# A change to a kernel

A Trainium2 kernel in raw Bass. Each change is traced through the code before it is run; then its result is given, and at the end why.

## The inputs

From the reference program:

~~~python
kernel_name = 'mk_audio_tower_d1_tok_audfeat512_r4_6028d5'
~~~

The reference program's inputs, by name, type and shape:

~~~text
x: float32 [8, 375, 128]
L0_tok_W: float32 [128, 640]
L0_tok_b: float32 [128]
L0_tok_gamma: float32 [128]
L0_tok_beta: float32 [128]
L0_attn_in_proj_w: float32 [512, 128]
L0_attn_x_proj_w: float32 [33, 256]
L0_attn_dt_w: float32 [256, 1]
L0_attn_dt_b: float32 [256]
L0_attn_conv_w: float32 [256, 1, 3]
L0_attn_conv_b: float32 [256]
L0_attn_A_log: float32 [256, 16]
L0_attn_D_param: float32 [256]
L0_attn_out_w: float32 [128, 256]
L0_attn_ln_g: float32 [256]
L0_attn_ln_b: float32 [256]
L0_ffn_w1: float32 [64, 128, 256]
L0_ffn_b1: float32 [64, 256]
L0_ffn_w2: float32 [64, 256, 128]
L0_ffn_b2: float32 [64, 128]
L0_ffn_router_w: float32 [128, 64]
L0_ffn_router_b: float32 [64]
~~~

## The kernel

This version passes the check below. Parts that the changes do not touch are left out, as marked.

~~~python
from contextlib import ExitStack
import numpy as np
import concourse.bass as bass
from concourse import mybir
F32 = mybir.dt.float32
F16 = mybir.dt.float16
BF16 = mybir.dt.bfloat16
ALU = mybir.AluOpType
ACT = mybir.ActivationFunctionType
AX = mybir.AxisListType
P = 128
SEQS, FRAMES, DIM = 8, 375, 128
TAPS = 5
T = FRAMES - TAPS + 1
TOKENS = SEQS * T
INNER, HALVES = 256, 2
STATES = 16
EXPERTS, HIDDEN, TOPK = 64, 256, 42
EPS = 1e-5
BIAS = 32
# ... lines 21 to 31 left out
BLOCKS = GROUP * HIDDEN // P
# ... lines 33 to 45 left out
def done(turn):
    return turn + 1 + BIAS
def build(nc, x, tok_w, tok_b, gamma, beta, in_w, xproj_w, dt_w, dt_b, conv_w, conv_b, a_log, d_par,
          out_w, ln_g, ln_b, w1, b1, w2, b2, router_w, router_b, out):
    with ExitStack() as kept:
        def keep(name, shape, dt=F32):
            return kept.enter_context(nc.sbuf_tensor(name, shape, dt))
        hT = keep("hT", [P, TOKENS])
        ident = keep("ident", [P, P])
        ones_ln = keep("ones_ln", [P, P])
# ... lines 56 to 71 left out
        with ExitStack() as for_tower:
            def keep_for_tower(name, shape):
                return for_tower.enter_context(nc.sbuf_tensor(name, shape, F32))
# ... lines 75 to 112 left out
    for at, num in enumerate(nums):
# ... lines 114 to 117 left out
def front(nc, kept, hT, ident, ones_ln, x, tok_w, tok_b, gamma, beta, later_loads):
    sems = []
    with ExitStack() as ctx:
        ctx.callback(clear, nc, sems)
        def sb(name, shape, dt=F32):
            return ctx.enter_context(nc.sbuf_tensor(name, shape, dt))
        def sem(name):
            sems.append(ctx.enter_context(nc.semaphore(name)))
            return sems[-1]
# ... lines 127 to 138 left out
        x_in = [sem(f"x_in{i}") for i in range(4)]
# ... lines 140 to 151 left out
        block = ctx.enter_context(nc.Block())
        @block.sync
        def _(sp):
            sp.dma_start(wrow[:], tok_w).then_inc(w_in, 16)
            for i, (a, z) in enumerate(load_tiles):
                sp.dma_start(rows[:, a:z, :], x_rows[a * P:z * P, :].rearrange("(n p) d -> p n d", p=P)
                             ).then_inc(x_in[i], 16)
            sp.dma_start(rows[0:LAST_ROWS, ROW_TILES - 1, :], x_rows[(ROW_TILES - 1) * P:ROWS, :]).then_inc(x_in[3], 16)
            for i, v in enumerate((tok_b, gamma, beta)):
                sp.dma_start(vecs[:, i:i + 1], v).then_inc(vecs_in, 16)
            for dst, src, into in later_loads:
                sp.dma_start(dst, src).then_inc(into, 16)
        @block.gpsimd
        def _(pool):
            pool.memset(ident[:], 0.0).then_inc(zeroed, 1)
            pool.wait_ge(zeroed, 1)
            pool.affine_select(out=ident[:], in_=ident[:], compare_op=ALU.not_equal, fill=1.0, base=0,
                               pattern=[[-1, P]], channel_multiplier=1).then_inc(ident_ready, 1)
            pool.memset(ones_ln[:], 1.0 / DIM).then_inc(ones_ready, 1)
        @block.tensor
        def _(pe):
# ... lines 173 to 201 left out
        def _(act):
# ... lines 203 to 213 left out
            for b in range(SEQS):
                act.wait_ge(conv_ready, b + 1)
                act.activation(hT[:, b * T:(b + 1) * T], conv[b % 4][:, 0:T], ACT.Identity,
                               bias=vecs[:, 0:1]).then_inc(y_ready, 1)
# ... lines 218 to 223 left out
            for b in range(SEQS):
                act.wait_ge(scaled, b + 1)
                act.activation(hT[:, b * T:(b + 1) * T], hT[:, b * T:(b + 1) * T], ACT.Relu,
                               bias=vecs[:, 2:3]).then_inc(normed, 1)
        @block.vector
        def _(dve):
            for b in range(SEQS):
                dve.wait_ge(y_ready, b + 1)
                dve.bn_stats(stats[:, b, :], hT[:, b * T:(b + 1) * T]).then_inc(stats_ready, 1)
            dve.wait_ge(stats_ready, SEQS)
            dve.bn_aggr(mv[:], stats[:].rearrange("p b s -> p (b s)")).then_inc(moments_ready, 1)
            dve.wait_ge(moments_ready, 1)
            dve.tensor_scalar(veps[:], mv[:, 1:2], EPS, None, ALU.add).then_inc(veps_ready, 1)
            dve.wait_ge(r0_squared, 1)
            dve.wait_ge(veps_ready, 1)
            dve.tensor_tensor(newton[:], r0sq[:], veps[:], ALU.mult).then_inc(newton_ready, 1)
            dve.wait_ge(newton_ready, 1)
            dve.tensor_scalar(newton[:], newton[:], -0.5, 1.5, ALU.mult, ALU.add).then_inc(newton_ready, 1)
            dve.wait_ge(newton_ready, 2)
            dve.tensor_tensor(rstd[:], newton[:], r0[:], ALU.mult).then_inc(rstd_ready, 1)
            dve.wait_ge(rstd_ready, 1)
            dve.wait_ge(vecs_in, 48)
            dve.tensor_tensor(gain[:], rstd[:], vecs[:, 1:2], ALU.mult).then_inc(gain_ready, 1)
            dve.wait_ge(gain_ready, 1)
            for b in range(SEQS):
                s = hT[:, b * T:(b + 1) * T]
                dve.tensor_scalar(s, s, mv[:, 0:1], gain[:, 0:1], ALU.subtract, ALU.mult).then_inc(scaled, 1)
def tower(nc, hT, ident, ones_ln, x_hi, x_lo, comb, weights, tower_in):
    sems = []
    with ExitStack() as ctx:
        ctx.callback(clear, nc, sems)
        def sb(name, shape, dt=F32):
            return ctx.enter_context(nc.sbuf_tensor(name, shape, dt))
        def bank(name, shape=(P, 512)):
            return ctx.enter_context(nc.psum_tensor(name, list(shape), F32))
        in_rows, xp_rows, out_rows, a_raw, taps, vec, dt_row, rw, rb = (
            weights[n] for n in ("in_rows", "xp_rows", "out_rows", "a_raw", "taps", "vec", "dt_row", "rw", "rb"))
        tap_rows = sb("tap_rows", [P, 3, HALVES, DIM])
        in_T = sb("in_T", [P, 3, HALVES, P])
        z_T = sb("z_T", [P, HALVES, P])
        xp_T = sb("xp_T", [P, HALVES, P])
# ... lines 265 to 267 left out
        a_capped = sb("a_capped", [P, HALVES, STATES])
        a_exp = sb("a_exp", [P, HALVES, STATES])
        a_neg = sb("a_neg", [P, HALVES, STATES])
        ones_row = sb("ones_row", [1, P])
        rw_half = sb("rw_half", [P, EXPERTS])
        ones_inner = sb("ones_inner", [P, P])
        pick_raw = sb("pick_raw", [P, 2 * STATES])
# ... lines 275 to 281 stand in the diff
        dt_quad = [sb(f"dt_quad{i}", [P, HALVES, T]) for i in range(2)]
        xc = [sb(f"xc{i}", [P, HALVES, T]) for i in range(2)]
        zg = [sb(f"zg{i}", [P, HALVES, T]) for i in range(2)]
        bc = [sb(f"bc{i}", [P, T], BF16) for i in range(2)]
        delta = [sb(f"delta{i}", [P, HALVES, T]) for i in range(2)]
# ... lines 287 to 293 stand in the diff
        yb, yz, cen2, sq2, yn = (sb(n, [P, HALVES, T]) for n in ("yb", "yz", "cen2", "sq2", "yn"))
        rs2, cen3, sq3, rs3, xn3 = (sb(n, [P, T]) for n in ("rs2", "cen3", "sq3", "rs3", "xn3"))
        eps, two = sb("eps", [P, 1]), sb("two", [P, 1])
        shift = [sb(f"shift{i}", [P, 1]) for i in range(2)]
        lnv, r0, r0sq, newton = (
            {i: sb(f"{n}{i}", [P, T]) for i in (1, 2, 3)} for n in ("lnv", "r0_", "r0sq", "newton"))
        top, ssum, srec, wsum, wrec = (sb(n, [P, 3]) for n in ("top", "ssum", "srec", "wsum", "wrec"))
        lg, ex, ew, wm = (sb(n, [P, 3, EXPERTS]) for n in ("lg", "ex", "ew", "wm"))
# ... lines 302 to 312 stand in the diff
        xp_zeroed, inner_ready, row_ready, pick_zeroed, pick_made, pick_ready = (
            sem(n) for n in ("xp_zeroed", "inner_ready", "row_ready", "pick_zeroed", "pick_made", "pick_ready"))
        tap_rows_ready, rw_ready = sem("tap_rows_ready"), sem("rw_ready")
        eps_ready, waited = sem("eps_ready"), sem("waited")
        zero_ready, a_capped_ready, a_exp_ready, a_neg_ready = (
            sem(n) for n in ("zero_ready", "a_capped_ready", "a_exp_ready", "a_neg_ready"))
        in_flipped, xp_flipped, out_flipped = sem("in_flipped"), sem("xp_flipped"), sem("out_flipped")
# ... lines 320 to 331 stand in the diff
            "cen1_ready", "rs1_ready", "xn1_ready", "rest_ready", "series_done", "delta_ready", "bx_ready", "scan_done",
            "y_ready2", "cen2_ready", "rs2_ready", "h_ready", "cen3_ready", "rs3_ready", "xn3_ready",
            "xlo_ready", "top_ready", "lg_ready", "ssum_ready", "srec_ready", "nsrec_ready", "qn_ready",
            "low_found", "low_dropped", "wm_ready", "wsum_ready", "wrec_ready", "bc_ready", "cw_ready", "comb_ready",
            *(f"vr_ready{i}" for i in (1, 2, 3)))}
# ... lines 337 to 343 stand in the diff
            return ap.unsqueeze(1).broadcast_to([P, HALVES, T])
        def over_experts(ap):
            return ap.unsqueeze(2).broadcast_to([P, 3, EXPERTS])
        NS = STATES
# ... lines 348 to 350 left out
        def rsqrt_scalar(act, i, b, var):
            act.wait_ge(ev[f"var{i}"], done(b))
            act.wait_ge(ev[f"rs{i}_ready"], done(b - 1))
            act.activation(lnv[i][:], var, ACT.Ln, bias=eps[:]).then_inc(ev[f"ln_taken{i}"], 1)
            act.wait_ge(ev[f"ln_taken{i}"], done(b))
            act.activation(r0[i][:], lnv[i][:], ACT.Exp, scale=-0.5).then_inc(ev[f"r0_ready{i}"], 1)
            act.wait_ge(ev[f"r0_ready{i}"], done(b))
            act.activation(r0sq[i][:], r0[i][:], ACT.Square).then_inc(ev[f"r0_squared{i}"], 1)
        def rsqrt_vector(dve, i, b, var, rs):
            dve.wait_ge(ev[f"r0_squared{i}"], done(b))
            dve.scalar_tensor_tensor(out=newton[i][:], in0=var, scalar=EPS, in1=r0sq[i][:],
                                     op0=ALU.add, op1=ALU.mult).then_inc(ev[f"vr_ready{i}"], 1)
            dve.wait_ge(ev[f"vr_ready{i}"], done(b))
            dve.scalar_tensor_tensor(out=rs[:], in0=newton[i][:], scalar=-3.0, in1=r0[i][:],
# ... lines 365 to 373 stand in the diff
            "x_high": 23, "x_low": 30, "top": 21, "exp": 18, "probs": 22, "exp_again": 20, "drop1": 24,
            "drop2": 24, "drop3": 25, "weights": 26, "comb_flip": 23, "comb_high": 28, "comb_low": 31,
        }
        def pre_tensor(pe, b, at):
# ... lines 378 to 410 stand in the diff
            if at == WHEN["sq1"]:
# ... lines 412 to 448 stand in the diff
                act.activation(dt_rec[:], dt_exp[:], ACT.Ln, bias=two[:]).then_inc(ev["dtln_ready"], 1)
                act.wait_ge(ev["dtln_ready"], done(b))
                act.activation(dt_rec[:], dt_rec[:], ACT.Exp, scale=-1.0).then_inc(ev["dtrec_ready"], 1)
            if at == WHEN["dt_squares"]:
                act.wait_ge(ev["dts_ready"], done(b))
                act.activation(dt_s2[:], dt_s[:], ACT.Square).then_inc(ev["dts2_ready"], 1)
                act.wait_ge(ev["dts2_ready"], done(b))
                for i in range(2):
                    last = act.activation(dt_quad[i][:], dt_s2[:], ACT.Square, bias=shift[i][:])
                last.then_inc(ev["dtquad_ready"], 1)
        def pre_vector(dve, b, at):
            q = parity(b)
            b = turn(b)
# ... lines 462 to 474 stand in the diff
                                  ).then_inc(ev["bc_ready"], 1)
            for i, before in enumerate((dt_s, dt_quad[0])):
                if at == WHEN[f"series{i + 1}"]:
                    if i == 0:
                        dve.wait_ge(ev["dtquad_ready"], done(b))
                    else:
                        dve.wait_ge(ev["series_done"], done(2 * b))
                    dve.scalar_tensor_tensor(out=dt_quad[i][:], in0=dt_quad[i][:], scalar=FACTORS[i][1], in1=before[:],
                                             op0=ALU.add, op1=ALU.mult).then_inc(ev["series_done"], 1)
            if at == WHEN["delta"]:
                dve.wait_ge(ev["series_done"], done(2 * b + 1))
                dve.wait_ge(ev["dA_ready"], done(NS * (b - 1) - 1))
                dve.wait_ge(ev["dx_ready"], done(b - 2))
                dve.scalar_tensor_tensor(out=delta[q][:], in0=dt_quad[1][:], scalar=LEADING, in1=dt_pos[:],
                                         op0=ALU.mult, op1=ALU.add).then_inc(ev["delta_ready"], 1)
        def make_norm1(eng, b):
            b = turn(b)
            eng.wait_ge(ev["rs1_ready"], done(b))
            eng.wait_ge(ev["z_ready"], done(2 * b - 1))
            eng.tensor_tensor(xn1[:, 1:T + 1], cen1[:], rs1[:], ALU.mult).then_inc(ev["xn1_ready"], 1)
        def make_norm3(eng, b):
# ... lines 496 to 499 left out
            eng.tensor_tensor(xn3[:], cen3[:], rs3[:], ALU.mult).then_inc(ev["xn3_ready"], 1)
        def make_dt_s(eng, b):
            b = turn(b)
            eng.wait_ge(ev["dtrec_ready"], done(b))
            eng.tensor_tensor(dt_s[:], dt_exp[:], dt_rec[:], ALU.mult).then_inc(ev["dts_ready"], 1)
        def make_dx(eng, b):
            q = parity(b)
            b = turn(b)
            eng.wait_ge(ev["delta_ready"], done(b))
            eng.wait_ge(ev["bx_ready"], done(NS * (b - 1) - 1))
            eng.tensor_tensor(dx[q][:], delta[q][:], xc[q][:], ALU.mult).then_inc(ev["dx_ready"], 1)
        def make_gate(eng, b):
# ... lines 512 to 514 left out
            eng.tensor_tensor(yz[:], yb[:], zg[q][:], ALU.mult).then_inc(ev["gated"], 1)
        def make_norm2(eng, b):
            b = turn(b)
            eng.wait_ge(ev["rs2_ready"], done(b))
            eng.tensor_tensor(yn[:], cen2[:], over_halves(rs2[:]), ALU.mult).then_inc(ev["yn_ready"], 1)
# ... lines 520 to 540 left out
            if at == WHEN["rsqrt3_vector"]:
                make_norm3(dve, b)
        def cast_states(pe, b, s):
# ... lines 544 to 555 stand in the diff
                pe.wait_ge(ev["y_ready2"], done(turn(b) - 1))
            pe.wait_ge(ev["hc_ready"], done(n))
            for h in range(HALVES):
                last = pe.matmul(ysum[h][:, 0:T], ident[:], hc[s % DEEP][:, h, :], start=(s == 0), stop=(s == NS - 1))
            last.then_inc(ev["summed"], 1)
            if s == NS - 1:
                pe.wait_ge(ev["summed"], done(n))
                pe.sem_inc(ev["ysum_ready"], 1)
        def scan_tensor(pe, b, s, following, previous, beside):
# ... lines 565 to 571 left out
            elif previous:
                sum_states(pe, previous, s - LAG + NS)
            beside(1)
        def decays(act, b, s):
            q, n = parity(b), NS * turn(b) + s
            if s == 0:
                act.wait_ge(ev["delta_ready"], done(turn(b)))
            act.wait_ge(ev["scan_done"], done(n - DEEP))
# ... lines 580 to 595 stand in the diff
                decays(act, following, s + AHEAD - NS)
            beside(0)
            beside(1)
        def scan_vector(dve, b, s, following, previous, beside):
            q, n = parity(b), NS * turn(b) + s
# ... lines 601 to 621 stand in the diff
            beside(1)
        def post_tensor(pe, b, at):
            b = turn(b)
# ... lines 625 to 630 left out
            if at == WHEN["var2"]:
                pe.wait_ge(ev["sq2_ready"], done(b))
# ... lines 633 to 640 left out
            if at == WHEN["mean3"]:
                pe.wait_ge(ev["h_ready"], done(b))
                pe.matmul(post[:, 0:T], ones_ln[:], tokens(hT, b), start=True, stop=True).then_inc(ev["mean3"], 1)
            if at == WHEN["var3"]:
                pe.wait_ge(ev["sq3_ready"], done(b))
                pe.matmul(post[:, 0:T], ones_ln[:], sq3[:], start=True, stop=True).then_inc(ev["var3"], 1)
# ... lines 647 to 657 left out
        def post_scalar(act, b, at):
            b = turn(b)
            if at == WHEN["sq2"]:
                act.wait_ge(ev["cen2_ready"], done(b))
                act.activation(sq2[:], cen2[:], ACT.Square).then_inc(ev["sq2_ready"], 1)
            if at == WHEN["rsqrt2_scalar"]:
                rsqrt_scalar(act, 2, b, post[:, 0:T])
            if at == WHEN["sq3"]:
                act.wait_ge(ev["cen3_ready"], done(b))
                act.activation(sq3[:], cen3[:], ACT.Square).then_inc(ev["sq3_ready"], 1)
            if at == WHEN["rsqrt3_scalar"]:
                rsqrt_scalar(act, 3, b, post[:, 0:T])
            if at == WHEN["x_high"]:
                act.wait_ge(ev["xn3_ready"], done(b))
                act.activation(tokens(x_hi, b), xn3[:], ACT.Copy, scale=-0.5 * XSCALE).then_inc(ev["xhi_ready"], 1)
            if at == WHEN["exp"]:
                act.wait_ge(ev["lg_ready"], done(b))
                act.activation(ex[:], lg[:], ACT.Exp).then_inc(ev["ex_ready"], 1)
# ... lines 676 to 680 left out
            if at == WHEN["comb_high"]:
                act.wait_ge(ev["comb_flipped"], done(b))
                act.activation(tokens(comb, b), post[:, 0:T], ACT.Copy, scale=CSCALE).then_inc(ev["comb_hi_ready"], 1)
        def post_vector(dve, b, at):
# ... lines 685 to 743 left out
            if at == WHEN["weights"]:
                dve.wait_ge(ev["low_dropped"], done(ROUNDS * b + ROUNDS - 1))
                dve.scalar_tensor_tensor(out=wm[:], in0=qn[:, :, 0:EXPERTS], scalar=-2.0, in1=ew[:],
                                         op0=ALU.is_gt, op1=ALU.mult).then_inc(ev["wm_ready"], 1)
                dve.wait_ge(ev["wm_ready"], done(b))
                dve.tensor_reduce(wsum[:], wm[:], AX.X, ALU.add).then_inc(ev["wsum_ready"], 1)
# ... lines 750 to 756 left out
            if at == WHEN["comb_low"]:
                dve.wait_ge(ev["comb_hi_ready"], done(b))
                low = tokens(comb, b, parts=slice(EXPERTS, P))
                dve.scalar_tensor_tensor(out=low, in0=post[EXPERTS:P, 0:T], scalar=CSCALE, in1=low,
                                         op0=ALU.mult, op1=ALU.subtract).then_inc(ev["comb_ready"], 1)
# ... lines 762 to 768 left out
        def turn(b):
            return b[0]
        def parity(b):
            return b[1]
        def steps(eng, pre_stage, scan_stage, post_stage, b, with_pre=True, with_post=True):
            t, q = b
            following = (t + 1, 1 - q) if with_pre else None
# ... lines 776 to 783 left out
        def alone(eng, stage, b, first=0, last=2 * STATES - 1):
            for at in range(first, last + 1):
                stage(eng, b, at)
        def run(eng, pre_stage, scan_stage, post_stage, first=0):
# ... lines 788 to 790 left out
            if pre_alone:
                alone(eng, pre_alone, (0, 0), first=first)
            if scan_stage is scan_tensor:
# ... lines 794 to 800 stand in the diff
            with eng.Fori(0, SEQS // 2 - 1) as i:
                steps(eng, pre_stage, scan_stage, post_stage, (2 * i + 1, 1))
                steps(eng, pre_stage, scan_stage, post_stage, (2 * i + 2, 0))
            steps(eng, pre_stage, scan_stage, post_stage, (SEQS - 1, 1), with_pre=False)
            if scan_stage is scan_tensor:
                for s in range(NS - LAG, NS):
                    sum_states(eng, (SEQS - 1, 1), s)
            if post_alone:
                alone(eng, post_alone, (SEQS - 1, 1))
# ... lines 810 to 817 stand in the diff
            pool.memset(ones_inner[:], 1.0 / INNER).then_inc(inner_ready, 1)
            pool.memset(ones_row[:], 1.0).then_inc(row_ready, 1)
            pool.memset(pick_raw[:], 0.0).then_inc(pick_zeroed, 1)
            for i in range(3):
                pool.wait_ge(pick_zeroed if i == 0 else pick_made, max(i, 1))
                pool.affine_select(out=pick_raw[:], in_=pick_raw[:], compare_op=ALU.not_equal, fill=1.0,
                                   base=-32 * (i + 1), pattern=[[-1, 2 * STATES]], channel_multiplier=1
                                   ).then_inc(pick_made, 1)
            pool.wait_ge(pick_made, 3)
            pool.tensor_copy(pick[:], pick_raw[:]).then_inc(pick_ready, 1)
# ... lines 828 to 831 left out
            pool.memset(xn1[:, 0:1], 0.0).then_inc(zero_ready, 1)
            pool.memset(xn1[:, T + 1:T + 2], 0.0).then_inc(zero_ready, 1)
# ... lines 834 to 836 left out
        @block.tensor
        def _(pe):
            start(pe, pe_events)
            pe.wait_ge(tower_in, TOWER_IN)
            alone(pe, pre_tensor, (0, 0), last=WHEN["mean1"])
            pe.wait_ge(tap_rows_ready, 1)
            for i in range(3):
# ... lines 844 to 854 stand in the diff
            last.then_inc(out_flipped, 1)
            alone(pe, pre_tensor, (0, 0), first=WHEN["mean1"] + 1, last=WHEN["var1"])
            pe.wait_ge(out_copied, 1)
            for h in range(HALVES):
                last = pe.matmul(post[:, 2 * P:2 * P + 1], out_T[:, h, :], vec[:, 4, h:h + 1], start=(h == 0), stop=(h == 1))
# ... lines 860 to 868 left out
            run(pe, pre_tensor, scan_tensor, post_tensor, first=WHEN["var1"] + 1)
        @block.scalar
        def _(act):
            start(act, act_events)
            act.wait_ge(tower_in, TOWER_IN)
            act.wait_ge(a_capped_ready, 1)
            act.activation(a_exp[:], a_capped[:], ACT.Exp).then_inc(a_exp_ready, 1)
            alone(act, pre_scalar, (0, 0), last=WHEN["sq1"])
            act.wait_ge(in_flipped, 1)
# ... lines 878 to 884 stand in the diff
            act.wait_ge(eps_ready, 4)
            run(act, pre_scalar, scan_scalar, post_scalar, first=WHEN["sq1"] + 1)
        @block.vector
        def _(dve):
            start(dve, dve_events)
            dve.wait_ge(tower_in, TOWER_IN)
            for i in range(3):
                for h in range(HALVES):
                    last = dve.tensor_scalar(tap_rows[:, i, h, :], in_rows[:, h, :], taps[:, h, i:i + 1], None, ALU.mult)
# ... lines 894 to 897 left out
            dve.tensor_scalar(a_neg[:], a_exp[:], -1.0, None, ALU.mult).then_inc(a_neg_ready, 1)
            dve.tensor_scalar(rw_half[:], rw[:], -0.5, None, ALU.mult).then_inc(rw_ready, 1)
            dve.memset(xp_T[:], 0.0).then_inc(xp_zeroed, 1)
# ... lines 901 to 909 stand in the diff
            dve.wait_ge(out_copied, 1)
            for h in range(HALVES):
                last = dve.tensor_scalar(out_gT[:, h, :], out_T[:, h, :], vec[:, 3, h:h + 1], -0.5, ALU.mult, ALU.mult)
# ... lines 913 to 916 left out
            dve.wait_ge(zero_ready, 2 + DEEP)
            run(dve, pre_vector, scan_vector, post_vector, first=WHEN["center1"] + 1)
def experts(nc, hT, ident, x_hi, x_lo, comb, early, first_in, w1, w2, out):
    sems = []
    with ExitStack() as ctx:
        ctx.callback(clear, nc, sems)
        def sb(name, shape, dt=F32):
            return ctx.enter_context(nc.sbuf_tensor(name, shape, dt))
        def bank(name):
            return ctx.enter_context(nc.psum_tensor(name, [P, 512], F32))
# ... lines 927 to 943 left out
        def sem(name):
            sems.append(ctx.enter_context(nc.semaphore(name)))
            return sems[-1]
        stage_in = [sem(f"stage{i}_in") for i in range(2)]
        split_hi, split_lo = [sem(f"split{i}_hi") for i in range(2)], sem("split_lo")
        sel_zeroed, sel_made, sel_ready = sem("sel_zeroed"), sem("sel_made"), sem("sel_ready")
        b2_hi_ready, b2_ready = sem("b2_hi_ready"), sem("b2_ready")
        up_ready = [sem(f"up{h}_ready") for h in range(HALVES)]
        cast_ready, gelu_done, m_ready = sem("cast_ready"), sem("gelu_done"), sem("m_ready")
        hi_ready, down_done = sem("hi_ready"), sem("down_done")
        lo_ready = {"dve": sem("dve_lo_ready"), "pool": sem("pool_lo_ready")}
        o_ready, o_flipped, rows_ready, stored = (
            sem("o_ready"), sem("o_flipped"), sem("rows_ready"), sem("stored"))
# ... lines 957 to 963 left out
        def tokens(buf, b):
            return buf[:, bass.ds(b * T, T)]
# ... lines 966 to 1022 left out
        def gelu(act, b, grp, j):
            n = EXPERTS * b + GROUP * grp + j
            act.wait_ge(m_ready, done(n - 2))
            for h in range(HALVES):
                act.wait_ge(up_ready[h], done(n))
                act.activation(g[j % 2][:, h, :], up_bank[j % 2][h][:, 0:T], ACT.Gelu, scale=1 / (XSCALE * WSCALE),
                               bias=b1_T[:, bass.ds(BLOCKS * grp + HALVES * j + h, 1)]).then_inc(gelu_done, 1)
# ... lines 1030 to 1107 left out
        def sequence(eng, group, b, first=False, end=False, between=None):
            for u in range(2):
                group(eng, b, u, u, first, False, end, between)
            with eng.Fori(1, GROUPS // 2 - 1) as pair:
                for u in range(2):
                    group(eng, b, 2 * pair + u, u, first, False, end)
            for u in range(2):
                group(eng, b, GROUPS - 2 + u, u, first, u == 1, end)
        block = ctx.enter_context(nc.Block())
        @block.sync
        def _(sp):
            sp.sem_inc(stored, BIAS)
            def load(g, layer, i):
                sp.wait_ge(split_lo, SPLITS * g + 2 * layer + i - 1)
                sp.dma_start(*weight_load(stage, w1, w2, g, layer, i)).then_inc(stage_in[i], 16)
            for i in range(2):
                load(0, 1, i)
            with sp.Fori(1, GROUPS) as g:
                for layer in range(LAYERS):
                    for i in range(2):
                        load(g, layer, i)
            rows = out.rearrange("b t d -> (b t) d")
            with sp.Fori(0, SEQS) as b:
                sp.wait_ge(rows_ready, done(b))
                sp.dma_start(rows[bass.ds(b * T, 2 * P), :].rearrange("(n p) d -> p n d", p=P), o_rows[:, 0:2, :]
                             ).then_inc(stored, 16)
                sp.dma_start(rows[bass.ds(b * T + 2 * P, T - 2 * P), :], o_rows[0:T - 2 * P, 2, :]).then_inc(stored, 16)
            sp.wait_ge(stored, 16 * STORES * SEQS + BIAS)
        @block.gpsimd
        def _(pool):
            pool.sem_inc(lo_ready["pool"], BIAS)
            pool.memset(sel_raw[:], 0.0).then_inc(sel_zeroed, 1)
            for i in range(2):
                pool.wait_ge(sel_zeroed if i == 0 else sel_made, 1)
                pool.affine_select(out=sel_raw[:], in_=sel_raw[:], compare_op=ALU.not_equal, fill=SELSCALE,
                                   base=-(EXPERTS - 1) - EXPERTS * i, pattern=[[1, EXPERTS]], channel_multiplier=1
                                   ).then_inc(sel_made, 1)
            pool.wait_ge(sel_made, 2)
            UNITS = P // GROUP
            for a, z in ((0, GROUP), (GROUP, EXPERTS)):
                pool.tensor_copy(sel[:, a * UNITS:z * UNITS].rearrange("p (e r) -> p e r", r=UNITS),
                                 sel_raw[:, a:z].unsqueeze(2).broadcast_to([P, z - a, UNITS])).then_inc(sel_ready, 1)
            sequence(pool, gpsimd_group, 0, first=True)
            with pool.Fori(1, SEQS - 1) as b:
                sequence(pool, gpsimd_group, b)
            sequence(pool, gpsimd_group, SEQS - 1, end=True)
        @block.tensor
        def _(pe):
            for s in (*up_ready, cast_ready, down_done, o_flipped):
                pe.sem_inc(s, BIAS)
            pe.wait_ge(sel_ready, 1)
            pe.wait_ge(b2_ready, 1)
            spread(pe, 0, 0, 0)
            pe.wait_ge(split_lo, 2)
            for j in range(LAG):
                up(pe, 0, 0, j)
            sequence(pe, tensor_group, 0, first=True)
            with pe.Fori(1, SEQS - 1) as b:
                sequence(pe, tensor_group, b, between=lambda: turn_back(pe, b - 1))
            sequence(pe, tensor_group, SEQS - 1, end=True, between=lambda: turn_back(pe, SEQS - 2))
            turn_back(pe, SEQS - 1)
        @block.scalar
        def _(act):
            def copy_rows(b):
                act.wait_ge(o_flipped, done(b))
                act.wait_ge(stored, 16 * STORES * b + BIAS)
                act.copy(o_rows[:, 0:2, :], turned[:, 0:2 * P].rearrange("p (n d) -> p n d", d=P))
                act.copy(o_rows[0:T - 2 * P, 2, :], turned[0:T - 2 * P, 2 * P:3 * P]).then_inc(rows_ready, 1)
            for s in (gelu_done, hi_ready, rows_ready):
                act.sem_inc(s, BIAS)
            act.wait_ge(first_in, FIRST_IN)
            for i in range(2):
                split_high(act, 0, 0, i)
            act.copy(b2_hi[:], b2_in[:]).then_inc(b2_hi_ready, 1)
            act.preload_act_table_set("gelu_and_others")
            sequence(act, scalar_group, 0, first=True)
            with act.Fori(1, SEQS - 1) as b:
                sequence(act, scalar_group, b, between=lambda: copy_rows(b - 1))
            sequence(act, scalar_group, SEQS - 1, end=True, between=lambda: copy_rows(SEQS - 2))
            copy_rows(SEQS - 1)
        @block.vector
        def _(dve):
            def add_up(b):
                dve.wait_ge(down_done, done(EXPERTS * b + EXPERTS - 1))
                dve.wait_ge(o_flipped, done(b - 1))
                dve.scalar_tensor_tensor(out=o_T[:], in0=y[:, 0:T], scalar=1 / CSCALE, in1=tokens(hT, b),
                                         op0=ALU.mult, op1=ALU.add).then_inc(o_ready, 1)
            for s in (m_ready, lo_ready["dve"], o_ready):
                dve.sem_inc(s, BIAS)
            dve.wait_ge(first_in, FIRST_IN)
            for i in range(2):
                split_low(dve, 0, 0, i)
            dve.wait_ge(b2_hi_ready, 1)
            dve.tensor_tensor(b2_lo[:], b2_in[:], b2_hi[:], ALU.subtract).then_inc(b2_ready, 1)
            sequence(dve, vector_group, 0, first=True)
            with dve.Fori(1, SEQS - 1) as b:
                sequence(dve, vector_group, b, between=lambda: add_up(b - 1))
            sequence(dve, vector_group, SEQS - 1, end=True, between=lambda: add_up(SEQS - 2))
            add_up(SEQS - 1)
# ... lines 1207 to 1232 left out
~~~

## The check

Each version is built for the chip and then run in the instruction-level simulator with its race detector on. The run must end, and the outputs must be finite and agree with the reference within bounds. A version can fail by a data race, a semaphore race, a deadlock, NaN or inf, wrong values, a read of memory that it has not written, or a refusal by the build. The simulator fills memory that was never written with NaN and refuses most reads of bytes that still belong to an earlier tile.

## Change 1, to the kernel above

~~~diff
--- before.py
+++ after.py
@@ -275,7 +275,8 @@
         pick = sb("pick", [P, 2 * STATES], BF16)
         cen1, sq1, rs1 = (sb(n, [P, T]) for n in ("cen1", "sq1", "rs1"))
         xn1 = sb("xn1", [P, T + 2])
-        d_row = sb("d_row", [1, T])
+        dbc = sb("dbc", [64, T])
+        raw = sb("raw", [P, 2 * HALVES, T])
         rest = sb("rest", [P, T])
         dt_pos, dt_abs, dt_exp, dt_rec, dt_s, dt_s2 = (
             sb(n, [P, HALVES, T]) for n in ("dt_pos", "dt_abs", "dt_exp", "dt_rec", "dt_s", "dt_s2"))
@@ -287,7 +288,6 @@
         dx = [sb(f"dx{i}", [P, HALVES, T]) for i in range(2)]
         DEEP, CAST_AHEAD, AHEAD, LAG = 4, 2, 2, 2
         dA = [sb(f"dA{i}", [P, HALVES, T]) for i in range(DEEP)]
-        bx = [sb(f"bx{i}", [P, HALVES, T]) for i in range(2)]
         hs = [sb(f"hs{i}", [P, HALVES, T]) for i in range(DEEP)]
         cs = [sb(f"cs{i}", [P, T]) for i in range(DEEP)]
         hc = [sb(f"hc{i}", [P, HALVES, T]) for i in range(DEEP)]
@@ -302,11 +302,13 @@
         qn = sb("qn", [P, 3, QCOLS])
         low8 = sb("low8", [P, 3, 8])
         cw = sb("cw", [P, 3, 2, EXPERTS])
-        bank_b = [bank(f"bank_b{i}") for i in range(2)]
-        bank_c = bank("bank_c")
+        pair = [bank(f"pair{i}", (P, 2 * 512)) for i in range(2)]
         ysum = [bank(f"ysum{i}") for i in range(HALVES)]
-        pre = [bank(f"pre{i}") for i in range(2)]
+        pre = bank("pre")
         post = bank("post")
+        c_rows = [nc.dram_tensor(f"c_rows{i}", (STATES, T), F32).ap() for i in range(2)]
+        def scan_in(i):
+            return pair[i][:, 512 - T:512 + T]
         def sem(name):
             sems.append(ctx.enter_context(nc.semaphore(name)))
             return sems[-1]
@@ -320,12 +322,12 @@
         in_copied, xp_copied, out_copied = sem("in_copied"), sem("xp_copied"), sem("out_copied")
         bias_summed, bias_ready = sem("bias_summed"), sem("bias_ready")
         pe_events = {n: sem(n) for n in (
-            "mean1", "var1", "xin_ready", "z_ready", "dbc_ready", "dt_ready", "b_cast", "c_cast",
+            "mean1", "var1", "xin_ready", "z_ready", "dbc_ready", "dt_ready", "b_cast",
             "summed", "ysum_ready", "mean2", "var2", "proj_ready", "mean3", "var3", "logits_ready",
             "comb_flipped")}
         act_events = {n: sem(n) for n in (
-            "sq1_ready", "xc_ready", "zg_ready", "drow_ready", "dtabs_ready", "dtexp_ready", "dtln_ready",
-            "dtrec_ready", "dts2_ready", "dtquad_ready", "dA_ready", "c_copied", "sq2_ready", "sq3_ready", "xhi_ready", "ex_ready",
+            "sq1_ready", "raw_ready", "xc_ready", "zg_ready", "drow_ready", "dtabs_ready", "dtexp_ready", "dtln_ready",
+            "dtrec_ready", "dts2_ready", "dtquad_ready", "dA_ready", "sq2_ready", "sq3_ready", "xhi_ready", "ex_ready",
             "ew_ready", "comb_hi_ready", "bc_hi_ready", "bc_mid_ready",
             *(f"{n}{i}" for n in ("ln_taken", "r0_ready", "r0_squared") for i in (1, 2, 3)))}
         dve_events = {n: sem(n) for n in (
@@ -337,7 +339,8 @@
         pool_events = {n: sem(n) for n in (
             "dts_ready", "dx_ready", "hc_ready",
             "gated", "yn_ready")}
-        ev = {**pe_events, **act_events, **dve_events, **pool_events}
+        sp_events = {n: sem(n) for n in ("c_stored", "c_in")}
+        ev = {**pe_events, **act_events, **dve_events, **pool_events, **sp_events}
         def tokens(buf, b, at=0, n=T, parts=slice(0, P)):
             return buf[parts, bass.ds(b * T + at, n)]
         def over_halves(ap):
@@ -365,9 +368,10 @@
                                      op0=ALU.add, op1=ALU.mult).then_inc(ev[f"rs{i}_ready"], 1)
         WHEN = {
             "mean1": 0, "center1": 2, "sq1": 5, "var1": 4, "rsqrt1_scalar": 7, "rsqrt1_vector": 9,
-            "norm1": 8, "x_in": 10, "silu": 12, "z_in": 11, "dbc": 15, "b_c_high": 16, "b_c_rest": 20,
-            "dt": 18, "b_c_mid": 21, "b_c_low": 29, "dt_abs": 20, "dt_exp": 20, "dt_rec": 20, "dt_s": 22,
-            "dt_squares": 22, "series1": 27, "series2": 28, "delta": 29, "dx": 27,
+            "norm1": 8, "x_in0": 9, "x_in1": 11, "z_in0": 13, "z_in1": 14, "raw0": 10, "raw1": 12, "raw2": 13, "raw3": 14,
+            "silu": 15, "dbc": 17, "b_c_high": 18, "b_c_rest": 20,
+            "dt0": 20, "dt1": 21, "b_c_mid": 22, "b_c_low": 29, "dt_abs0": 20, "dt_abs1": 21, "dt_exp": 22, "dt_rec": 22, "dt_s": 24,
+            "dt_squares": 24, "series1": 27, "series2": 28, "delta": 29, "dx": 27,
             "sum_up": 4, "gate": 3, "mean2": 6, "center2": 8, "sq2": 9, "var2": 9, "rsqrt2_scalar": 10,
             "rsqrt2_vector": 10, "norm2": 10, "out_proj": 11, "residual": 14, "mean3": 12, "center3": 15,
             "sq3": 13, "var3": 13, "rsqrt3_scalar": 14, "rsqrt3_vector": 19, "norm3": 17, "logits": 17,
@@ -378,33 +382,38 @@
             q = parity(b)
             b = turn(b)
             if at == WHEN["mean1"]:
-                pe.wait_ge(ev["dtabs_ready"], done(b - 1))
-                pe.matmul(pre[0][:, 0:T], ones_ln[:], tokens(hT, b), start=True, stop=True).then_inc(ev["mean1"], 1)
+                pe.wait_ge(ev["dtabs_ready"], done(2 * b - 1))
+                pe.matmul(pre[:, 0:T], ones_ln[:], tokens(hT, b), start=True, stop=True).then_inc(ev["mean1"], 1)
             if at == WHEN["var1"]:
                 pe.wait_ge(ev["sq1_ready"], done(b))
-                pe.matmul(pre[1][:, 0:T], ones_ln[:], sq1[:], start=True, stop=True).then_inc(ev["var1"], 1)
-            if at == WHEN["x_in"]:
-                pe.wait_ge(ev["xn1_ready"], done(b))
+                pe.matmul(pre[:, 0:T], ones_ln[:], sq1[:], start=True, stop=True).then_inc(ev["var1"], 1)
+            for h in range(HALVES):
+                if at == WHEN[f"x_in{h}"]:
+                    if h == 0:
+                        pe.wait_ge(ev["xn1_ready"], done(b))
+                    else:
+                        pe.wait_ge(ev["raw_ready"], done(4 * b))
+                    for i in range(3):
+                        last = pe.matmul(pre[:, 0:T], in_T[:, i, h, :], xn1[:, i:i + T], start=(i == 0), stop=(i == 2))
+                    last.then_inc(ev["xin_ready"], 1)
+            for h in range(HALVES):
+                if at == WHEN[f"z_in{h}"]:
+                    pe.wait_ge(ev["raw_ready"], done(4 * b + 1 + h))
+                    pe.matmul(pre[:, 0:T], z_T[:, h, :], xn1[:, 1:T + 1], start=True, stop=True).then_inc(ev["z_ready"], 1)
+            if at == WHEN["dbc"]:
+                pe.wait_ge(ev["xc_ready"], done(b))
                 for h in range(HALVES):
-                    for i in range(3):
-                        last = pe.matmul(pre[h][:, 0:T], in_T[:, i, h, :], xn1[:, i:i + T], start=(i == 0), stop=(i == 2))
-                    last.then_inc(ev["xin_ready"], 1)
-            if at == WHEN["z_in"]:
-                for h in range(HALVES):
-                    pe.wait_ge(ev["xc_ready"], done(2 * b + h))
-                    pe.matmul(pre[h][:, 0:T], z_T[:, h, :], xn1[:, 1:T + 1], start=True, stop=True
-                              ).then_inc(ev["z_ready"], 1)
-            if at == WHEN["dbc"]:
-                pe.wait_ge(ev["zg_ready"], done(b))
-                for h in range(HALVES):
-                    last = pe.matmul(pre[0][:, 0:T], xp_T[:, h, :], xc[q][:, h, :], start=(h == 0), stop=(h == 1))
+                    last = pe.matmul(pre[:, 0:T], xp_T[:, h, :], xc[q][:, h, :], start=(h == 0), stop=(h == 1))
                 last.then_inc(ev["dbc_ready"], 1)
-            if at == WHEN["dt"]:
-                pe.wait_ge(ev["drow_ready"], done(b))
-                pe.wait_ge(ev["rest_ready"], done(b))
-                for h in range(HALVES):
-                    last = pe.matmul(pre[h][:, 0:T], dt_row[0:1, h * P:(h + 1) * P], d_row[0:1, :], start=True, stop=True)
-                last.then_inc(ev["dt_ready"], 1)
+            for h in range(HALVES):
+                if at == WHEN[f"dt{h}"]:
+                    if h == 0:
+                        pe.wait_ge(ev["drow_ready"], done(b))
+                        pe.wait_ge(ev["rest_ready"], done(b))
+                    else:
+                        pe.wait_ge(ev["dtabs_ready"], done(2 * b))
+                    pe.matmul(pre[:, 0:T], dt_row[0:1, h * P:(h + 1) * P], dbc[0:1, :], start=True, stop=True
+                              ).then_inc(ev["dt_ready"], 1)
         def pre_scalar(act, b, at):
             q = parity(b)
             b = turn(b)
@@ -412,37 +421,46 @@
                 act.wait_ge(ev["cen1_ready"], done(b))
                 act.activation(sq1[:], cen1[:], ACT.Square).then_inc(ev["sq1_ready"], 1)
             if at == WHEN["rsqrt1_scalar"]:
-                rsqrt_scalar(act, 1, b, pre[1][:, 0:T])
+                rsqrt_scalar(act, 1, b, pre[:, 0:T])
+            for i in range(2 * HALVES):
+                if at == WHEN[f"raw{i}"]:
+                    if i == 0:
+                        act.wait_ge(ev["zg_ready"], done(b - 1))
+                    if i < HALVES:
+                        act.wait_ge(ev["xin_ready"], done(2 * b + i))
+                        act.activation(raw[:, i, :], pre[:, 0:T], ACT.Identity, bias=vec[:, 0, i:i + 1]
+                                       ).then_inc(ev["raw_ready"], 1)
+                    else:
+                        act.wait_ge(ev["z_ready"], done(2 * b + i - HALVES))
+                        act.copy(raw[:, i, :], pre[:, 0:T]).then_inc(ev["raw_ready"], 1)
             if at == WHEN["silu"]:
                 act.preload_act_table_set("silu_and_others")
+                act.wait_ge(ev["raw_ready"], done(4 * b + 3))
                 act.wait_ge(ev["y_ready2"], done(b - 2))
-                for h in range(HALVES):
-                    act.wait_ge(ev["xin_ready"], done(2 * b + h))
-                    act.activation(xc[q][:, h, :], pre[h][:, 0:T], ACT.Silu, bias=vec[:, 0, h:h + 1]
-                                   ).then_inc(ev["xc_ready"], 1)
+                act.activation(xc[q][:], raw[:, 0:HALVES, :], ACT.Silu).then_inc(ev["xc_ready"], 1)
                 act.wait_ge(ev["gated"], done(b - 2))
-                for h in range(HALVES):
-                    act.wait_ge(ev["z_ready"], done(2 * b + h))
-                    last = act.activation(zg[q][:, h, :], pre[h][:, 0:T], ACT.Silu)
-                last.then_inc(ev["zg_ready"], 1)
+                act.activation(zg[q][:], raw[:, HALVES:2 * HALVES, :], ACT.Silu).then_inc(ev["zg_ready"], 1)
                 act.preload_act_table_set("natural_log_exp_and_others")
             if at == WHEN["b_c_high"]:
                 act.wait_ge(ev["dbc_ready"], done(b))
-                act.copy(d_row[0:1, :], pre[0][0:1, 0:T]).then_inc(ev["drow_ready"], 1)
-                act.wait_ge(ev["c_cast"], done(NS * (b - 1) - 1))
-                act.copy(bc[q][:], pre[0][:, 0:T]).then_inc(ev["bc_hi_ready"], 1)
+                act.wait_ge(ev["dt_ready"], done(2 * b - 1))
+                act.wait_ge(ev["c_stored"], 16 * b + BIAS)
+                act.copy(dbc[:], pre[0:64, 0:T]).then_inc(ev["drow_ready"], 1)
+                act.wait_ge(ev["b_cast"], done(NS * (b - 1) - 1))
+                act.copy(bc[q][:], pre[:, 0:T]).then_inc(ev["bc_hi_ready"], 1)
             if at == WHEN["b_c_mid"]:
                 act.wait_ge(ev["rest_ready"], done(b))
                 act.copy(bc[q][64:128, :], rest[64:128, :]).then_inc(ev["bc_mid_ready"], 1)
-            if at == WHEN["dt_abs"]:
-                act.wait_ge(ev["dt_ready"], done(b))
-                act.wait_ge(ev["delta_ready"], done(b - 1))
-                for h in range(HALVES):
-                    act.activation(dt_pos[:, h, :], pre[h][:, 0:T], ACT.Relu, bias=vec[:, 1, h:h + 1])
-                    last = act.activation(dt_abs[:, h, :], pre[h][:, 0:T], ACT.Abs, bias=vec[:, 1, h:h + 1])
-                last.then_inc(ev["dtabs_ready"], 1)
+            for h in range(HALVES):
+                if at == WHEN[f"dt_abs{h}"]:
+                    act.wait_ge(ev["dt_ready"], done(2 * b + h))
+                    if h == 0:
+                        act.wait_ge(ev["delta_ready"], done(b - 1))
+                    act.activation(dt_pos[:, h, :], pre[:, 0:T], ACT.Relu, bias=vec[:, 1, h:h + 1])
+                    act.activation(dt_abs[:, h, :], pre[:, 0:T], ACT.Abs, bias=vec[:, 1, h:h + 1]
+                                   ).then_inc(ev["dtabs_ready"], 1)
             if at == WHEN["dt_exp"]:
-                act.wait_ge(ev["dtabs_ready"], done(b))
+                act.wait_ge(ev["dtabs_ready"], done(2 * b + 1))
                 act.activation(dt_exp[:], dt_abs[:], ACT.Exp, scale=-1.0).then_inc(ev["dtexp_ready"], 1)
             if at == WHEN["dt_rec"]:
                 act.wait_ge(ev["dtexp_ready"], done(b))
@@ -462,13 +480,13 @@
             if at == WHEN["center1"]:
                 dve.wait_ge(ev["mean1"], done(b))
                 dve.wait_ge(ev["xn1_ready"], done(b - 1))
-                dve.tensor_tensor(cen1[:], tokens(hT, b), pre[0][:, 0:T], ALU.subtract).then_inc(ev["cen1_ready"], 1)
+                dve.tensor_tensor(cen1[:], tokens(hT, b), pre[:, 0:T], ALU.subtract).then_inc(ev["cen1_ready"], 1)
             if at == WHEN["rsqrt1_vector"]:
                 dve.wait_ge(ev["xn1_ready"], done(b - 1))
-                rsqrt_vector(dve, 1, b, pre[1][:, 0:T], rs1)
+                rsqrt_vector(dve, 1, b, pre[:, 0:T], rs1)
             if at == WHEN["b_c_rest"]:
                 dve.wait_ge(ev["bc_hi_ready"], done(b))
-                dve.tensor_tensor(rest[:], pre[0][:, 0:T], bc[q][:], ALU.subtract).then_inc(ev["rest_ready"], 1)
+                dve.tensor_tensor(rest[:], pre[:, 0:T], bc[q][:], ALU.subtract).then_inc(ev["rest_ready"], 1)
             if at == WHEN["b_c_low"]:
                 dve.wait_ge(ev["bc_mid_ready"], done(b))
                 dve.tensor_tensor(bc[q][96:128, :], rest[96:128, :], bc[q][96:128, :], ALU.subtract
@@ -544,12 +562,11 @@
             q, n = parity(b), NS * turn(b) + s
             if s == 0:
                 pe.wait_ge(ev["bc_ready"], done(turn(b)))
-            pe.wait_ge(ev["bx_ready"], done(n - 2))
-            pe.matmul(bank_b[s % 2][:, 0:T], pick[:, s:s + 1].broadcast_to([P, P]), bc[q][:], start=True, stop=True
-                      ).then_inc(ev["b_cast"], 1)
-            pe.wait_ge(ev["c_copied"], done(n - 1))
-            pe.matmul(bank_c[:, 0:T], pick[:, NS + s:NS + s + 1].broadcast_to([P, P]), bc[q][:], start=True, stop=True
-                      ).then_inc(ev["c_cast"], 1)
+            pe.wait_ge(ev["scan_done"], done(n - 2))
+            for h in range(HALVES):
+                last = pe.matmul(scan_in(s % 2)[:, h * T:(h + 1) * T], pick[:, s:s + 1].broadcast_to([P, P]), bc[q][:],
+                                 start=True, stop=True)
+            last.then_inc(ev["b_cast"], 1)
         def sum_states(pe, b, s):
             n = NS * turn(b) + s
             if s == 0:
@@ -580,16 +597,7 @@
             for h in range(HALVES):
                 last = act.activation(dA[s % DEEP][:, h, 1:T], delta[q][:, h, 1:T], ACT.Exp, scale=a_neg[:, h, s:s + 1])
             last.then_inc(ev["dA_ready"], 1)
-        def copy_c(act, b, s):
-            n = NS * turn(b) + s
-            act.wait_ge(ev["c_cast"], done(n))
-            act.wait_ge(ev["hc_ready"], done(n - DEEP))
-            act.copy(cs[s % DEEP][:], bank_c[:, 0:T]).then_inc(ev["c_copied"], 1)
         def scan_scalar(act, b, s, following, previous, beside):
-            if s + 1 < NS:
-                copy_c(act, b, s + 1)
-            elif following:
-                copy_c(act, following, 0)
             if s + AHEAD < NS:
                 decays(act, b, s + AHEAD)
             elif following:
@@ -601,21 +609,23 @@
             if s == 0:
                 dve.wait_ge(ev["dx_ready"], done(turn(b)))
             dve.wait_ge(ev["b_cast"], done(n))
-            dve.tensor_tensor(bx[s % 2][:], dx[q][:], over_halves(bank_b[s % 2][:, 0:T]), ALU.mult).then_inc(ev["bx_ready"], 1)
+            bx = scan_in(s % 2)
+            by_half = bx.rearrange("p (h t) -> p h t", t=T)
+            dve.tensor_tensor(by_half, dx[q][:], by_half, ALU.mult).then_inc(ev["bx_ready"], 1)
             beside(0)
             dve.wait_ge(ev["bx_ready"], done(n))
             dve.wait_ge(ev["dA_ready"], done(n))
             dve.wait_ge(ev["hc_ready"], done(n - DEEP))
             dve.tensor_tensor_scan(hs[s % DEEP][:].rearrange("p h t -> p (h t)"),
                                    dA[s % DEEP][:].rearrange("p h t -> p (h t)"),
-                                   bx[s % 2][:].rearrange("p h t -> p (h t)"), 0.0, ALU.mult, ALU.add
+                                   bx, 0.0, ALU.mult, ALU.add
                                    ).then_inc(ev["scan_done"], 1)
             beside(1)
         def scan_gpsimd(pool, b, s, following, previous, beside):
             n = NS * turn(b) + s
             beside(0)
             pool.wait_ge(ev["scan_done"], done(n))
-            pool.wait_ge(ev["c_copied"], done(n))
+            pool.wait_ge(ev["c_in"], 16 * (n + 1) + BIAS)
             pool.wait_ge(ev["summed"], done(n - DEEP))
             pool.tensor_tensor(hc[s % DEEP][:], hs[s % DEEP][:], over_halves(cs[s % DEEP][:]), ALU.mult
                                ).then_inc(ev["hc_ready"], 1)
@@ -794,7 +804,6 @@
                 for s in range(CAST_AHEAD):
                     cast_states(eng, (0, 0), s)
             if scan_stage is scan_scalar:
-                copy_c(eng, (0, 0), 0)
                 for s in range(AHEAD):
                     decays(eng, (0, 0), s)
             steps(eng, pre_stage, scan_stage, post_stage, (0, 0), with_post=False)
@@ -810,8 +819,25 @@
         def start(eng, events):
             for name in events:
                 eng.sem_inc(ev[name], BIAS)
-        tap_banks = [ysum[0], ysum[1], bank_c]
+        tap_banks = [ysum[0], ysum[1], pair[0][:, 0:512]]
+        in_bank, xp_bank = pair[0][:, 512:1024], pair[1][:, 0:512]
         block = ctx.enter_context(nc.Block())
+        @block.sync
+        def _(sp):
+            start(sp, sp_events)
+            def load_states(t, q):
+                for s in range(NS):
+                    n = NS * t + s
+                    sp.wait_ge(ev["hc_ready"], done(n - DEEP))
+                    sp.dma_start(cs[s % DEEP][:], c_rows[q][s:s + 1, :].broadcast_to([P, T])).then_inc(ev["c_in"], 16)
+            def sequence(t, q):
+                sp.wait_ge(ev["drow_ready"], done(t))
+                sp.dma_start(c_rows[q], dbc[48:64, :]).then_inc(ev["c_stored"], 16)
+                sp.wait_ge(ev["c_stored"], 16 * (t + 1) + BIAS)
+                load_states(t, q)
+            with sp.Fori(0, SEQS // 2) as i:
+                for q in range(2):
+                    sequence(2 * i + q, q)
         @block.gpsimd
         def _(pool):
             start(pool, pool_events)
@@ -844,11 +870,11 @@
                 for h in range(HALVES):
                     pe.transpose(tap_banks[i][:, h * P:(h + 1) * P], tap_rows[:, i, h, :], ident[:])
             for h in range(HALVES):
-                last = pe.transpose(bank_b[0][:, h * P:(h + 1) * P], in_rows[:, HALVES + h, :], ident[:])
+                last = pe.transpose(in_bank[:, h * P:(h + 1) * P], in_rows[:, HALVES + h, :], ident[:])
             last.then_inc(in_flipped, 1)
             NX = 1 + 2 * STATES
             for h in range(HALVES):
-                last = pe.transpose(bank_b[1][:, h * P:h * P + NX], xp_rows[:, h * P:(h + 1) * P], ident[0:NX, 0:NX])
+                last = pe.transpose(xp_bank[:, h * P:h * P + NX], xp_rows[:, h * P:(h + 1) * P], ident[0:NX, 0:NX])
             last.then_inc(xp_flipped, 1)
             for h in range(HALVES):
                 last = pe.transpose(post[:, h * P:(h + 1) * P], out_rows[:, h * P:(h + 1) * P], ident[:])
@@ -878,7 +904,7 @@
             for i in range(3):
                 act.activation(in_T[:, i, :, :], tap_banks[i][:, 0:HALVES * P].rearrange("p (n e) -> p n e", e=P),
                                ACT.Copy, scale=-0.5)
-            act.activation(z_T[:], bank_b[0][:, 0:HALVES * P].rearrange("p (n e) -> p n e", e=P),
+            act.activation(z_T[:], in_bank[:, 0:HALVES * P].rearrange("p (n e) -> p n e", e=P),
                            ACT.Copy, scale=-0.5).then_inc(in_copied, 1)
             act.wait_ge(a_neg_ready, 1)
             act.wait_ge(zero_ready, 2 + DEEP)
@@ -901,9 +927,9 @@
             dve.wait_ge(xp_zeroed, 1)
             dve.wait_ge(xp_flipped, 1)
             for h in range(HALVES):
-                dve.tensor_copy(xp_T[:, h, 0:1], bank_b[1][:, h * P:h * P + 1])
+                dve.tensor_copy(xp_T[:, h, 0:1], xp_bank[:, h * P:h * P + 1])
                 for g in range(1, 4):
-                    last = dve.tensor_copy(xp_T[:, h, 32 * g:32 * (g + 1)], bank_b[1][:, h * P + 1:h * P + 1 + 2 * STATES])
+                    last = dve.tensor_copy(xp_T[:, h, 32 * g:32 * (g + 1)], xp_bank[:, h * P + 1:h * P + 1 + 2 * STATES])
             last.then_inc(xp_copied, 1)
             dve.wait_ge(out_flipped, 1)
             dve.tensor_copy(out_T[:], post[:, 0:HALVES * P].rearrange("p (h d) -> p h d", d=P)).then_inc(out_copied, 1)
~~~

### Trace

1. The diff, hunk by hunk.
 - SBUF: `d_row` gives way to `dbc` [64,T] and `raw` [P,4,T]; the `bx` pair goes.
 - PSUM: `pair` is two tensors of [P,1024], with one `pre` in place of two; `bank_b` and `bank_c` go. DRAM `c_rows` (two of [16,T]) and `scan_in` arrive.
 - Semaphores: `c_cast` and `c_copied` leave; `raw_ready`, `c_stored` and `c_in` join.
 - `WHEN` gets per-half positions.
 - `pre_tensor`, `pre_scalar` and `pre_vector` run everything through the one `pre` bank.
 - `cast_states` casts B into both halves of `scan_in`; the C cast and `copy_c` go.
 - `scan_vector` multiplies in place in PSUM and scans from there. `scan_gpsimd` waits on `c_in`.
 - A new sync program stores C rows to DRAM and loads them broadcast into `cs`.
 - Setup transposes use slices of `pair`.

2. Space. T = 371. Removed SBUF: 2*2*371*4 + 1484 = 7420 bytes per partition. Added: 1484 + 4*1484 = 7420. PSUM: 4 (`pair`) + 2 + 1 + 1 = 8 banks, all that exist. Both fit.

3. Does a matmul cross a bank? `pair[i][:, 512 - T:512 + T]` is columns 141 to 882. Half 0 writes 141..511 and half 1 writes 512..882, one bank each, both with `start=True`. The split falls exactly on the boundary.

4. Operands on VectorE. The multiply takes `dx[q]` from SBUF and `by_half` from PSUM; the scan takes `dA` from SBUF and `bx` from PSUM. Each has one PSUM tensor input, the limit in the Trainium skill's PSUM page, and the PSUM write is fp32. In `scan_gpsimd`, GpSimd touches only `hs`, `cs` and `hc`, all SBUF.

5. Can PE refill `scan_in(s % 2)` while VectorE uses it? PE waits `scan_done` at `done(n - 2)`. For n=0 and 1 that is 31 and 32, met by the starting 32. For n=2 it is 33, raised by scan 0, the last reader of pair 0. For n=127 it is 158, from scan 125. The multiply waits `b_cast` at `done(n)`, and the scan waits `bx_ready` at `done(n)`. Ordered throughout.

6. The single `pre` bank, turn b. `mean1` waits `dtabs_ready` at `done(2b - 1)`, both halves of the last turn. `var1` waits `sq1_ready`, which follows `cen1_ready`. `x_in0` waits `xn1_ready`, after `rs1_ready`, after VectorE read the variance. `x_in1` waits raw 4b, `z_in0` 4b+1, `z_in1` 4b+2. `dbc` waits `xc_ready`, which follows raw 4b+3. `dt0` waits `drow_ready` and `rest_ready`; the latter follows `bc_hi_ready`. `dt1` waits `dtabs_ready` at `done(2b)`. No two engines meet in the bank.

7. Reuse of the SBUF buffers. `raw` index 0 waits `zg_ready` at `done(b - 1)`, the later of its two Silu readers. `dbc` is rewritten after `dt_ready` at `done(2b - 1)` and after `c_stored` at 16b+32, which is b finished stores. `bc[q]` waits for the casts of turn b-2. `xc_ready` now rises once per turn; the printed wait uses `done(b)`, and whether left-out lines wait on it is not visible.

8. Are rows 48..63 of `dbc` C? `xp_T` columns 32..63 take the 32 state columns, B in 32..47 and C in 48..63. The C pick used column NS+s, which is partition 48+s in the first group. The values are the right ones, in fp32.

9. Sync queue and deadlock. Turn 0: `drow_ready` at 33 comes from ScalarE, whose `c_stored` wait is 32, already met. The store then raises `c_stored` to 48, and the loads start. Load n waits `hc_ready` at `done(n - 4)`. Turn t+1's store comes after load 16t+15 is issued, which needs product 16t+11. That product needs only loads already issued. ScalarE at turn t+1 needs the store of t, which precedes turn t's loads. No cycle appears.

10. `c_stored`: one store is in flight at a time, since sync waits 16(t+1)+32 before going on. That count is unambiguous.

11. `c_in` next. The lines are `sp.wait_ge(ev["hc_ready"], done(n - DEEP))`, then the load with `.then_inc(ev["c_in"], 16)`, and on GpSimd `pool.wait_ge(ev["c_in"], 16 * (n + 1) + BIAS)`. Can several loads be in flight? For n=0,1,2,3 the waits are 29, 30, 31 and 32, all met by the starting 32. So four DMAs into `cs[0]` to `cs[3]` are issued back to back, all raising one semaphore.

12. Is the wait for load 0, c_in >= 48, met only by load 0? The Trainium skill's DMA page says each DMA's 16 is made of separate per-engine increments, that completion is not FIFO per issuing engine, and that two DMAs in flight on one semaphore let the earlier wait pass on the later one's increments. Load 0 may give 12 while load 1 gives 4: the count is 48 and some of `cs[0]` has not landed. No other wait on GpSimd covers it; `scan_done` concerns `hs` and `summed` concerns `hc`.

13. Middle trip, n=20: load 20 is issued after product 16, while loads 17, 18 and 19 may be outstanding. The wait for 17 is 16*18+32 = 320, which increments of 18 to 20 can help reach. Last trip, n=127: the wait is 2080, the total of all 128 loads, so only that one is exact. The kernel elsewhere gives each separately awaited load its own semaphore (`x_in[i]`), gives each stage buffer its own (`stage_in[i]`), or waits for a full total (`vecs_in` at 48).

14. Setup use of `pair`. The tap bank, `in_bank` and `xp_bank` are distinct banks with the same readers and signals as before; the PE waits before the first casts are in lines left out.

15. Ranking. Bank order, space and values close. The fault is the shared `c_in` with up to four loads in flight, present from the first product on. It should be reported as a wait that different increments can meet; the possible stale read of `cs` is its consequence and ranks second as a data race.

Verdict before the run: it fails with a semaphore race (chance of passing: 7 in 100).

### Result

The version failed with a semaphore race.

~~~text
SemaphoreRace: Pool (I-508) waits for semaphore $232 c_in >= 48, which can be met by SP (I-312) (incremented it to 32), SP (I-336) (incremented it to 48) and also by SP (I-312) (incremented it to 32), SP (I-348) (incremented it to 96): on hardware the wait may pass after either.
~~~

## Trying a fix

Step 12 finds it: Pool's `c_in >= 48` is product 0's wait. I-312 is the starting 32, I-336 load 0, and I-348, reaching 96, load 3. A repair can give each of the `DEEP` slots of `cs` its own count.

~~~diff
--- before.py
+++ after.py
@@ -340,5 +340,5 @@
             "dts_ready", "dx_ready", "hc_ready",
             "gated", "yn_ready")}
-        sp_events = {n: sem(n) for n in ("c_stored", "c_in")}
+        sp_events = {n: sem(n) for n in ("c_stored", *(f"c_in{i}" for i in range(DEEP)))}
         ev = {**pe_events, **act_events, **dve_events, **pool_events, **sp_events}
         def tokens(buf, b, at=0, n=T, parts=slice(0, P)):
@@ -626,5 +626,5 @@
             beside(0)
             pool.wait_ge(ev["scan_done"], done(n))
-            pool.wait_ge(ev["c_in"], 16 * (n + 1) + BIAS)
+            pool.wait_ge(ev[f"c_in{s % DEEP}"], 16 * (NS // DEEP * turn(b) + s // DEEP + 1) + BIAS)
             pool.wait_ge(ev["summed"], done(n - DEEP))
             pool.tensor_tensor(hc[s % DEEP][:], hs[s % DEEP][:], over_halves(cs[s % DEEP][:]), ALU.mult
@@ -830,5 +830,6 @@
                     n = NS * t + s
                     sp.wait_ge(ev["hc_ready"], done(n - DEEP))
-                    sp.dma_start(cs[s % DEEP][:], c_rows[q][s:s + 1, :].broadcast_to([P, T])).then_inc(ev["c_in"], 16)
+                    sp.dma_start(cs[s % DEEP][:], c_rows[q][s:s + 1, :].broadcast_to([P, T])
+                                 ).then_inc(ev[f"c_in{s % DEEP}"], 16)
             def sequence(t, q):
                 sp.wait_ge(ev["drow_ready"], done(t))
~~~

Load n+4 reuses a slot's semaphore only after `hc_ready` shows product n, which has waited for load n, so one load per semaphore is in flight. Slot counts rise by four loads a turn: 48 first, 544 last. Three more semaphores are needed; the message's $232 suggests room below 256. `c_stored` keeps one store in flight. The main risk is a second fault hidden so far in the single `pre` bank or in left-out waits. Chance of passing: 83 in 100.

The patched version deadlocked.

~~~text
DeadlockException: Deadlock detected!
simulate(): machine quiescent with 11 timeline(s) still parked — deadlock:
  Core 0: DVE waits for ACT, ACT waits for DVE.
  The program has branches, so an instruction said to be still to come may never run.
  Core 0: DVE is stuck at I-2835 (TensorTensor, kernel.py:489): bc_hi_ready (Sem182) is 34 and must be >= 35. ACT I-2115 (TensorCopy, kernel.py:450) would add 1, but comes 4 instructions after I-2103, where ACT is stuck; 1 more instruction would add to it.
  Core 0: ACT is stuck at I-2103 (Activation, kernel.py:685): lg_ready (Sem210) is 32 and must be >= 33. DVE I-2843 (TensorTensor, kernel.py:729) would add 1, but comes 4 instructions after I-2835, where DVE is stuck; 3 more instructions would add to it.
[cut]
~~~

### A second try, on top of the first

The first try's cause stands: the `c_in` report is gone, and a deadlock it hid shows. DVE needs `bc_hi_ready` 35, `done(2)`: `b_c_rest` of turn 2 at position 20. ACT needs `lg_ready` 33, `done(0)`: `exp` of turn 0 at 18. I-2115 comes after I-2103, so ACT takes `exp` before `b_c_high`, which the change moved from 16 to that same 18. DVE's `lg_ready` producer, likely in the left-out `top` at 21, comes after its `b_c_rest`. Each engine holds what the other awaits. The message is cut after these two. A repair can put `b_c_high` before `exp` on ACT. Position 17 does: `silu` is at 15 and PE's `dbc` at 17, so the single-bank order stays. Moving `b_c_rest` past `top` would only lengthen the wait on `pre`.

~~~diff
--- before.py
+++ after.py
@@ -370,5 +370,5 @@
             "mean1": 0, "center1": 2, "sq1": 5, "var1": 4, "rsqrt1_scalar": 7, "rsqrt1_vector": 9,
             "norm1": 8, "x_in0": 9, "x_in1": 11, "z_in0": 13, "z_in1": 14, "raw0": 10, "raw1": 12, "raw2": 13, "raw3": 14,
-            "silu": 15, "dbc": 17, "b_c_high": 18, "b_c_rest": 20,
+            "silu": 15, "dbc": 17, "b_c_high": 17, "b_c_rest": 20,
             "dt0": 20, "dt1": 21, "b_c_mid": 22, "b_c_low": 29, "dt_abs0": 20, "dt_abs1": 21, "dt_exp": 22, "dt_rec": 22, "dt_s": 24,
             "dt_squares": 24, "series1": 27, "series2": 28, "delta": 29, "dx": 27,
~~~

ACT now raises `bc_hi_ready` before parking at `exp`, so DVE passes `b_c_rest` and reaches the logits. PE's `dbc` may follow `logits`, which likely needs `rsqrt3_vector` at DVE 19; that precedes DVE 20, so no cycle returns. Later, `exp_again` and `dt_abs0` share 20, but DVE's `probs` at 22 likely needs only `exp`. No wait or buffer changes. Left-out post stages, and races not yet reached, remain the risk. Chance of passing: 79 in 100.

The patched version passed the check.

The run confirms that the patched version ends with right values and no race, in the simulator; it was not run on a chip. It cures both faults and keeps the whole change; `b_c_high` moves one position earlier. "Would only lengthen the wait on `pre`" is too strong: `b_c_rest` past `top` would likely break the cycle too. The positions of `top`, `logits` and `probs` are printed; what each of them waits for and raises was guessed from left-out lines.

## Why change 1 failed

A wait for a count proves a particular load only if no increment that the wait did not count can stand in for one of that load's. By the Trainium skill's DMA page each DMA's 16 is a sum of separate increments, so loads in flight together must not share a semaphore that is awaited one load at a time. Before the change `copy_c` filled `cs` on ScalarE, and each copy raised `c_copied` by one on completion, in that engine's order. By that page a chip can read stale parts of `cs`, hence wrong values; not run.

The second fault has its own rule: an engine that is parked at a wait runs nothing behind it, so the order of stages within each engine is part of the dependency graph. Before the change `b_c_high` stood at 16, ahead of `exp`, and that order kept the graph free of the cycle.

The trace in hindsight. The forecast was right about the race; steps 11 and 12 decided it. Step 9's "No cycle appears" follows only the sync queue; the new `WHEN` positions, which step 1 merely lists, were not checked across engines, and the first try ran into a deadlock there. Step 15's "The fault" therefore names one of two. Step 7 left the waits on `xc_ready` in unprinted lines open and step 14 the PE waits before the first casts; the patched version, which keeps those lines, settles both for the simulator only.

To carry over. When a change moves data into DMAs that fill a ring of buffers, count how many the issuing wait lets fly at once; if more than one raises the same semaphore, a wait whose count leaves out a load that can be in flight with its own does not prove that its own load has landed. When a change moves stages of a schedule, walk each engine's new order against the others: a stage moved behind a wait can close a cycle.
